# A change to a kernel

A Trainium2 kernel in raw Bass. Each change is traced through the code before it is run; then its result is given, and at the end why.

## The inputs

The reference program's inputs, by name, type and shape:

~~~text
x: float32 [32, 128, 512]
ctx_2048: float32 [32, 128, 512]
L0_attn_Wq: float32 [512, 512]
L0_attn_Wk: float32 [512, 512]
L0_attn_Wv: float32 [512, 512]
L0_attn_Wo: float32 [512, 512]
L0_xattn_gamma: float32 []
L0_ffn_w1: float32 [2048, 512]
L0_ffn_b1: float32 [2048]
L0_ffn_ln_g: float32 [2048]
L0_ffn_ln_b: float32 [2048]
L0_ffn_w2: float32 [512, 2048]
L0_ffn_b2: float32 [512]
~~~

## The kernel

This version passes the check below. Parts that the changes do not touch are left out, as marked.

~~~python
from contextlib import ExitStack
import concourse.bass as bass
import numpy as np
from concourse import mybir
F32 = mybir.dt.float32
F32R = mybir.dt.float32r
BF16 = mybir.dt.bfloat16
ALU = mybir.AluOpType
ACT = mybir.ActivationFunctionType
AX = mybir.AxisListType
P = 128
S = 128
D = 512
KC = D // P
NH = 16
DH = D // NH
HPC = P // DH
XH = 8
XD = S // XH
F = 2048
# ... lines 21 to 31 stand in the diff
def later(b):
    return not (isinstance(b, int) and b == 0)
def pipeline(eng, NB, depth, step, also=None):
# ... lines 35 to 42 left out
def self_attention(nc, NB, t_in, scratch):
    with ExitStack() as ctx:
        def sb(name, shape, dt=F32):
            return ctx.enter_context(nc.sbuf_tensor("a_" + name, shape, dt))
        def sem(name):
            return ctx.enter_context(nc.semaphore("a_" + name))
# ... lines 49 to 53 left out
        ident = sb("ident", [P, P])
# ... lines 55 to 71 left out
        smax = sb("smax", [P, NH])
        prob = sb("prob", [P, NH, P])
# ... lines 74 to 80 left out
        mv = sb("mv", [P, 2])
        vare = sb("vare", [P, 1])
# ... lines 83 to 93 stand in the diff
        const_ld = sem("const_ld")
        w_hi_done = sem("w_hi_done")
# ... lines 96 to 112 left out
        score_done = sem("score_done")
        smax_done = sem("smax_done")
        sub_done = sem("sub_done")
        exp_done = sem("exp_done")
# ... lines 117 to 119 left out
        av_done = sem("av_done")
# ... lines 121 to 130 left out
        x1_split = sem("x1_split")
        c_split = sem("c_split")
        pool_passed = sem("pool_passed")
        dve_passed = sem("dve_passed")
        CONSTS = 4 + HPC
        block = ctx.enter_context(nc.Block())
        @block.sync
        def _(sp):
            def load_weight(n, w):
                sp.dma_start(stage[n][:, :, :], t_in[w]).then_inc(w_ld[n], 16)
            def step(t, on):
                if on(0):
                    if later(t):
                        sp.wait_ge(xT_split, t)
                    sp.dma_start(xT[:, :], rows(t_in["xT"], t)).then_inc(xT_ld, 16)
# ... lines 146 to 171 stand in the diff
            for c, d in ((ident[:, :], t_in["ident"]), (ident_b[:, :], t_in["ident_b"]), (cos[:, :], t_in["cos"]),
                         (sin[:, :], t_in["sin"])):
                sp.dma_start(c, d).then_inc(const_ld, 16)
            for h in range(HPC):
                sp.dma_start(mask4[:, h, :], t_in["mask"]).then_inc(const_ld, 16)
# ... lines 177 to 186 left out
            sp.wait_ge(part_st, 16 * PARTS * NB)
            sp.wait_ge(cpart_st, 16 * PARTS * NB)
        @block.gpsimd
        def _(pool):
            pool.memset(neg_half[:, :], -0.5).then_inc(pool_const, 1)
            def copy(out, in_):
                pool.sem_inc(pool_passed, 1)
                return pool.tensor_scalar(out, in_, 1.0, 0.0, ALU.mult, ALU.add)
            def split_xT(b):
# ... lines 196 to 198 left out
                copy(xT_hi[:, :, :], xT[:, :].rearrange("p (c n) -> p c n", c=KC)).then_inc(xT_hi_done, 1)
                pool.wait_ge(xT_hi_done, b + 1)
                pool.tensor_tensor(xT_lo[:, :, :], xT[:, :].rearrange("p (c n) -> p c n", c=KC),
                                   xT_hi[:, :, :].bitcast(F32), ALU.subtract).then_inc(xT_split, 1)
            def rope_q(b):
# ... lines 204 to 209 left out
                for e in range(2):
                    pool.tensor_tensor(s3[:, :, e:DH:2], q3[:, :, 1 - e:DH:2],
                                       sin[:, e:DH:2].unsqueeze(1).broadcast_to([P, NH, DH // 2]),
                                       ALU.mult).then_inc(q_rope, 1)
                pool.tensor_tensor(r3, q3, cos[:, :].unsqueeze(1).broadcast_to([P, NH, DH]),
# ... lines 215 to 228 stand in the diff
                    pool.wait_ge(x1_done, b)
                pool.tensor_tensor(rstd[:, :], vare[:, :], neg_half[:, :], ALU.pow).then_inc(rstd_done, 1)
            def split_x1(b):
# ... lines 232 to 243 stand in the diff
                if on(1):
                    split_ctx(t - 1)
# ... lines 246 to 251 left out
            pool.wait_ge(const_ld, 16 * CONSTS)
            pipeline(pool, NB, 3, step)
        @block.scalar
        def _(act):
            for n in (1, 0, 2, 3):
                act.wait_ge(w_ld[n], 16)
                dst = w_hi[:, :, n * D:(n + 1) * D] if n < 3 else wo_hi[:, :, :]
                act.activation(dst, stage[n][:, :, :], ACT.Copy).then_inc(w_hi_done, 1)
            def query(b):
# ... lines 261 to 263 left out
                act.activation(q_raw[:, :], q_ps[:, :], ACT.Copy).then_inc(q_raw_done, 1)
            def values(b):
                act.wait_ge(proj_done, 3 * b + 3)
                if later(b):
                    act.wait_ge(av_done, 2 * b)
                else:
                    act.wait_ge(rden_done, 1)
                act.activation(v1[:, :, 0:DH], v_ps[:, :].rearrange("p (h d) -> p h d", h=NH),
                               ACT.Copy).then_inc(v_done, 1)
            def k_transposed(b):
                act.wait_ge(tr_done, 2 * b + 1)
                if later(b):
                    act.wait_ge(score_done, 4 * b)
                for j in range(HPC):
                    lo, hi = DH * j, DH * (j + 1)
                    last = act.activation(kT[lo:hi, :, j, :],
                                          k_ps[lo:hi, :].rearrange("p (c n) -> p c n", c=KC), ACT.Copy)
                last.then_inc(trT_done, 1)
            def q_transposed(b):
                act.wait_ge(tr_done, 2 * b + 2)
                if later(b):
                    act.wait_ge(score_done, 4 * b)
                act.activation(qT[:, :, :], q_ps[:, :].rearrange("p (c n) -> p c n", c=KC),
                               ACT.Copy).then_inc(trT_done, 1)
            def exponentials(b, g):
                act.wait_ge(sub_done, 4 * b + 2 * g + 2)
                act.activation(prob[:, 8 * g:8 * g + 8, :], prob[:, 8 * g:8 * g + 8, :], ACT.Exp,
                               scale=float(1.0 / np.sqrt(np.float32(DH)))).then_inc(exp_done, 1)
            def prob_transposed(b, g):
                act.wait_ge(pT_done, 4 * b + g + 1)
                if g == 0 and later(b):
                    act.wait_ge(av_done, 2 * b - 1)
                act.activation(probT[:, 4 * g:4 * g + 4, :], bank[g][:, :].rearrange("p (h n) -> p h n", h=4),
                               ACT.Copy).then_inc(pT_act, 1)
            def out_high(b):
# ... lines 299 to 301 left out
                act.activation(oT_hi[:, :, :], o_ps[:, :].rearrange("p (c n) -> p c n", c=KC),
                               ACT.Copy).then_inc(oT_hi_done, 1)
# ... lines 304 to 320 left out
        def _(dve):
            dve.memset(kT[:, :, :, :].rearrange("p c j n -> p (c j n)"), 0.0).then_inc(k_rope, 1)
            dve.memset(v1[:, :, :].rearrange("p h d -> p (h d)"), 1.0).then_inc(rden_done, 1)
            for done, n in enumerate((1, 0, 2, 3)):
# ... lines 325 to 327 left out
                dve.tensor_tensor(lo, stage[n][:, :, :], hi.bitcast(F32), ALU.subtract).then_inc(w_lo_done, 1)
            def rope_k(b):
# ... lines 330 to 335 left out
                for e in range(2):
                    dve.tensor_tensor(s3[:, :, e:DH:2], k3[:, :, 1 - e:DH:2],
                                      sin[:, e:DH:2].unsqueeze(1).broadcast_to([P, NH, DH // 2]),
                                      ALU.mult).then_inc(k_rope, 1)
                dve.tensor_tensor(c3, k3, cos[:, :].unsqueeze(1).broadcast_to([P, NH, DH]),
                                  ALU.mult).then_inc(k_rope, 1)
                dve.wait_ge(k_rope, 4 * b + 4)
                dve.tensor_tensor(k_rot[:, :], k_cos[:, :], k_sin[:, :], ALU.add).then_inc(k_rope, 1)
            def out_low(b):
                dve.wait_ge(oT_hi_done, b + 1)
                dve.tensor_tensor(oT_lo[:, :, :], o_ps[:, :].rearrange("p (c n) -> p c n", c=KC),
                                  oT_hi[:, :, :].bitcast(F32), ALU.subtract).then_inc(oT_lo_done, 1)
            def maxima(b, g):
                dve.wait_ge(score_done, 4 * b + g + 1)
                dve.tensor_reduce(smax[:, 4 * g:4 * g + 4], bank[g][:, :].rearrange("p (h n) -> p h n", h=4), AX.X,
                                  ALU.max).then_inc(smax_done, 1)
            def shift(b, g):
# ... lines 353 to 355 left out
                dve.tensor_tensor(prob[:, 4 * g:4 * g + 4, :], bank[g][:, :].rearrange("p (h n) -> p h n", h=4),
                                  smax[:, 4 * g:4 * g + 4].unsqueeze(2).broadcast_to([P, 4, P]),
                                  ALU.subtract).then_inc(sub_done, 1)
            def residual(b):
# ... lines 360 to 363 left out
                dve.tensor_tensor(x1_sum[:, :], v_ps[:, :], x[:, :], ALU.add).then_inc(sum_done, 1)
            def statistics(b):
# ... lines 366 to 368 left out
                dve.sem_inc(dve_passed, 1)
                dve.bn_aggr(mv[:, :], bn[:, :]).then_inc(stat_done, 1)
                dve.wait_ge(stat_done, 3 * b + 2)
                dve.tensor_scalar(vare[:, :], mv[:, 1:2], EPS, None, ALU.add).then_inc(stat_done, 1)
            def norm_x1(b):
# ... lines 374 to 380 stand in the diff
                dve.wait_ge(pT_done, 4 * b + g + 1)
                if g == 2 and later(b):
                    dve.wait_ge(av_done, 2 * b)
                dve.tensor_copy(probT[:, 4 * g:4 * g + 4, :],
                                bank[g][:, :].rearrange("p (h n) -> p h n", h=4)).then_inc(pT_dve, 1)
            def normalise(b, g):
                av = (o_ps, bank[0])[g]
                a3 = av[:, 0:8 * (DH + 1)].rearrange("p (h d) -> p h d", h=8)
                dve.wait_ge(av_done, 2 * b + 1 + g)
# ... lines 390 to 393 left out
                dve.tensor_tensor(o[:, 8 * g:8 * g + 8, :], a3[:, :, 0:DH],
                                  rden[:, 8 * g:8 * g + 8].unsqueeze(2).broadcast_to([P, 8, DH]),
                                  ALU.mult).then_inc(o_done, 1)
# ... lines 397 to 423 left out
            dve.wait_ge(const_ld, 16 * CONSTS)
            pipeline(dve, NB, 2, step)
        @block.tensor
        def _(pe):
# ... lines 428 to 434 left out
            def project(b, n):
# ... lines 436 to 447 left out
                cols = slice(n * D, (n + 1) * D)
                triple(ps[:, :], xT_hi, xT_lo, w_hi[:, :, cols], w_lo[:, :, cols]).then_inc(proj_done, 1)
            def transpose(b, src, dst, ready, at):
                pe.wait_ge(ready, at)
                for c in range(KC):
                    last = pe.transpose(dst[:, c * P:(c + 1) * P], src[:, c * P:(c + 1) * P], ident[:, :])
                last.then_inc(tr_done, 1)
            def scores(b, c):
# ... lines 456 to 466 left out
                pe.matmul(bank[c][:, :], ident_b[:, :], mask4[:, :, :].rearrange("p j n -> p (j n)"),
                          start=False, stop=True).then_inc(score_done, 1)
            def transpose_out(b):
                pe.wait_ge(o_done, 2 * b + 2)
                for c in range(KC):
                    last = pe.transpose(o_ps[:, c * P:(c + 1) * P],
                                        o[:, c * HPC:(c + 1) * HPC, :].rearrange("p h d -> p (h d)"), ident[:, :])
# ... lines 474 to 484 left out
            def transpose_prob(b, g):
                pe.wait_ge(exp_done, 2 * b + g // 2 + 1)
                for h in range(4 * g, 4 * g + 4):
                    last = pe.transpose(bank[g][:, (h % 4) * P:(h % 4 + 1) * P], prob[:, h, :], ident[:, :])
                last.then_inc(pT_done, 1)
            def attend(b, g):
# ... lines 491 to 501 left out
                last.then_inc(av_done, 1)
# ... lines 503 to 532 left out
                    transpose_prob(t - 1, 2)
            pe.wait_ge(const_ld, 16 * CONSTS)
# ... lines 535 to 573 stand in the diff
        cT_ld = sem("cT_ld")
        vT_done = sem("vT_done")
        score_done = sem("score_done")
        exp_done = sem("exp_done")
        max_score = sem("max_score")
        max_done = sem("max_done")
        mt_done = sem("mt_done")
        neg_done = sem("neg_done")
        part_done = sem("part_done")
        max_ld = [[sem(f"max_ld{p}{g}") for g in range(2)] for p in range(2)]
        av_done = sem("av_done")
        heads_done = sem("heads_done")
        heads_st = [sem(f"heads_st{g}") for g in range(2)]
        den_ld = sem("den_ld")
        rden_done = sem("rden_done")
        rden_st = sem("rden_st")
# ... lines 590 to 596 stand in the diff
        def before(s, p):
            return (s + p - 1, 1 - p)
# ... lines 599 to 603 left out
            pair(NB // 2 - 1, False, True)
        @block.sync
# ... lines 606 to 620 stand in the diff
                sp.wait_ge(heads_done, 2 * b + g + 1)
                sp.dma_start(scratch["heads"][bass.ds(b * (2 * P) + g * P, P), :], heads[g][:, :]).then_inc(
                    heads_st[g], 16)
            def load_den(b):
                for g in range(2):
                    sp.wait_ge(heads_st[g], 16 * b + 16)
                    src = scratch["heads"][bass.ds(b * (2 * P) + g * P, P), :].rearrange(
                        "(h r) q -> h r q", r=2 * XD)[:, XD, :]
                    sp.dma_start(den[64 * g:64 * (g + 1), :], src).then_inc(den_ld, 16)
# ... lines 630 to 635 stand in the diff
            load_stacks(0, 0, 1)
            load_cT(0)
            for g in range(2):
                load_stacks(0, 1, g)
            def load_weights(m, c):
                cols = slice(c * F, (c + 1) * F)
                sp.dma_start(ffn_stage[m][:, cols], t_in[("w1T", "w2T")[m]][:, cols]).then_inc(ffn_ld[m], 16)
            def step(s, p, first, last, load, weights=((), ())):
# ... lines 644 to 646 left out
                    load_cT(t + 1)
                if not first:
# ... lines 649 to 655 stand in the diff
                if not first:
# ... lines 657 to 663 stand in the diff
            def pair(s, first, last):
                weights = [((), ()), ((), ())]
# ... lines 666 to 676 left out
                sp.wait_ge(heads_st[g], 16 * NB)
            sp.wait_ge(rden_st, 16 * NB)
# ... lines 679 to 721 stand in the diff
                store_max(s, p, 1, first=first)
                if not last:
                    values(*after(s, p), first=first)
                    store_max(*after(s, p), 0)
            def pair(s, first, last):
                step(s, 0, first, False)
                step(s, 1, False, last)
            pairs(pool, pair)
# ... lines 730 to 776 stand in the diff
                dve.wait_ge(rden_done, 2 * b + 2)
                if not first:
                    dve.wait_ge(rden_st, 16 * b)
# ... lines 780 to 797 stand in the diff
                            dve.tensor_reduce(ffn_abs[:, m, c:c + 1], ffn_stage[m][:, c * F:(c + 1) * F], AX.X,
                                              ALU.add, apply_absolute_value=True).then_inc(ffn_sums, 1)
# ... lines 800 to 804 left out
            dve.wait_ge(ffn_sums, 2 * KC)
        @block.tensor
# ... lines 807 to 875 stand in the diff
        def sb(name, shape, dt=F32):
            return ctx.enter_context(nc.sbuf_tensor("c_" + name, shape, dt))
        def sem(name):
            return ctx.enter_context(nc.semaphore("c_" + name))
# ... lines 880 to 884 left out
        ones = sb("ones", [P, P])
# ... lines 886 to 894 left out
        x1 = sb("x1", [P, D])
# ... lines 896 to 942 left out
        h_ps = [ctx.enter_context(nc.psum_tensor(f"c_h{i}", [P, D], F32)) for i in range(N1)]
        xqT_ps = ctx.enter_context(nc.psum_tensor("c_xqT_ps", [P, 2 * D], BF16))
        hqT_ps = [ctx.enter_context(nc.psum_tensor(f"c_hqT_ps{i}", [P, 2 * D], BF16)) for i in range(2)]
        y_ps = ctx.enter_context(nc.psum_tensor("c_y_ps", [P, D], F32))
        const_ld = sem("const_ld")
# ... lines 948 to 1001 left out
        def _(sp):
# ... lines 1003 to 1008 left out
            def step(t, on):
                if on(0):
                    if later(t):
                        sp.wait_ge(x2_sum_done, t)
                    src = scratch["heads"][bass.ds(t * (2 * P), 2 * P), :].rearrange(
                        "(h r) q -> h r q", r=2 * XD)[:, 0:XD, :]
                    sp.dma_start(head[:, :], src).then_inc(up_ld, 16)
                    src = scratch["rden"][bass.ds(t * XH, XH), :].unsqueeze(1).broadcast_to([XH, XD, D])
# ... lines 1017 to 1034 left out
        def _(pool):
            pool.memset(neg_half[:, :], -0.5).then_inc(pool_const, 1)
            pool.memset(magic[:, :], ROUND).then_inc(pool_const, 1)
            def unshift(m, c):
                dst = (w1 if m == 0 else w2)[:, :, :].rearrange("p a b -> p (a b)")
# ... lines 1040 to 1108 left out
        def _(act):
            act.wait_ge(pool_const, 2)
            def scale(m, c):
                if c == 0:
                    act.wait_ge(w_red, 3 * m + 3)
                part = stage[m][:, c * F:(c + 1) * F]
                act.activation(part, part, ACT.Identity, bias=magic[:, 0:1],
                               scale=w_scale[:, m:m + 1]).then_inc(w_scaled, 1)
# ... lines 1117 to 1127 left out
            def normalise(b):
# ... lines 1129 to 1131 left out
                act.activation(h_norm[:, :], h_act[:, :], ACT.Identity, bias=mid_bias[:, 0:1],
                               scale=mid_rstd[:, 0:1]).then_inc(norm_done, 1)
# ... lines 1134 to 1138 left out
            def round_h(b):
# ... lines 1140 to 1142 left out
                act.activation(hq_f[:, :], h_ln[:, :], ACT.Identity, bias=magic[:, 0:1],
                               scale=dn_q[:, 0:1]).then_inc(hq_f_done, 1)
# ... lines 1145 to 1185 left out
        def _(dve):
# ... lines 1187 to 1193 left out
            def clip(m, c):
                part = stage[m][:, c * F:(c + 1) * F]
# ... lines 1196 to 1285 left out
            def quantise_x2(b):
# ... lines 1287 to 1291 left out
                dve.tensor_scalar(xq[:, :], xq_f[:, :], ROUND, 127.0, ALU.subtract, ALU.min).then_inc(xq_done, 1)
            def x2_norm(b):
# ... lines 1294 to 1297 left out
                dve.tensor_scalar(x2[:, :], x2_sum[:, :], up_mv[:, 0:1], up_rstd[:, 0:1], ALU.subtract,
                                  ALU.mult).then_inc(x2_done, 1)
            def final_norm(b):
# ... lines 1301 to 1303 left out
                dve.tensor_scalar(result[:, :], y_sum[:, :], dn_mv[:, 0:1], dn_rstd[:, 0:1], ALU.subtract,
                                  ALU.mult).then_inc(result_done, 1)
            def quantise_h(b):
# ... lines 1307 to 1309 left out
                dve.tensor_scalar(hq[:, :], hq_f[:, :], ROUND, 127.0, ALU.subtract, ALU.min).then_inc(hq_done, 1)
# ... lines 1311 to 1364 left out
        def _(pe):
            pe.wait_ge(const_ld, 16 * CONSTS)
            for m in range(2):
                pe.wait_ge(w_red, 3 * m + 1)
                pe.matmul(y_ps[:, m:m + 1], ones[:, :], w_sum[:, m:m + 1], start=True, stop=True).then_inc(w_tot, 1)
            def transpose_h(b, g):
# ... lines 1371 to 1373 left out
                for c in range(8):
                    at = (8 * g + c) * P
                    last = pe.transpose(hqT_ps[g][:, c * P:(c + 1) * P], hq[:, at:at + P], ident_b[:, :])
# ... lines 1377 to 1417 left out
def decoder_layer(nc, NB, t_in, out):
    def dram(name, shape, dt=F32):
# ... lines 1420 to 1427 stand in the diff
    self_attention(nc, NB, t_in, {"x1": x1, "x_part": x_part, "c_part": c_part})
    with ExitStack() as ctx:
        stage = [ctx.enter_context(nc.sbuf_tensor(f"stage{m}", [P, KC * F], F32)) for m in range(2)]
        w_abs = ctx.enter_context(nc.sbuf_tensor("w_abs", [P, 2, KC], F32))
        cross_attention(nc, NB, t_in, {"x_part": x_part, "c_part": c_part, "heads": heads, "rden": per_part},
                        stage, w_abs)
        feed_forward(nc, NB, t_in, {"heads": heads, "rden": rden, "x1": x1, "x2": x2}, stage, w_abs, out)
def tables():
# ... lines 1436 to 1440 left out
    return {
        "cos": np.repeat(cos, 2, axis=1).astype(np.float32),
        "sin": np.stack([-sin, sin], axis=-1).reshape(S, DH).astype(np.float32),
        "ident": np.eye(P, dtype=np.float32),
        "ident_b": bf16(np.eye(P)),
        "mask": bf16(np.where(np.tril(np.ones((P, P), bool)), 0.0, MASKED)),
        "ones": np.ones((P, P), np.float32),
    }
def kernel(**inputs):
# ... lines 1450 to 1452 left out
    x, ctx = a["x"], a["ctx_2048"]
    NB = x.shape[0]
# ... lines 1455 to 1458 left out
    arrays = {
        "x": np.ascontiguousarray(x).reshape(NB * P, D), "xT": features_first(x),
        "ctx": np.ascontiguousarray(ctx).reshape(NB * P, D), "ctxT": features_first(ctx),
# ... lines 1462 to 1477 left out
~~~

## The check

Each version is built for the chip and then run in the instruction-level simulator with its race detector on. The run must end, and the outputs must be finite and agree with the reference within bounds. A version can fail by a data race, a semaphore race, a deadlock, NaN or inf, wrong values, a read of memory that it has not written, or a refusal by the build. The simulator fills memory that was never written with NaN and refuses most reads of bytes that still belong to an earlier tile. The race detector takes semaphore waits and drains, with what follows from them, as order. Queue order serves between TensorE's matmuls and transposes, except in the row-tile case below; on another engine it does not order a compute instruction's write after an earlier compute instruction's read, whatever the distance. It also counts as data races, when nothing orders them, two engines on one PSUM bank and 32-partition quadrant, reads included; two matmuls from different row tiles of one tiling mode into one bank and quadrant; and two Pool instructions in which different Q7 cores both read or both write the same 16 partitions, the cores being counted from each operand's start partition. A wait on an engine's compute instruction covers its earlier compute instructions. Most reads of SBUF or PSUM bytes last written under another tensor's name are refused, padding included.

## Change 1, to the kernel above

~~~diff
--- before.py
+++ after.py
@@ -21,11 +21,12 @@
 FC = F // P
 EPS = 1e-5
 MASKED = -1e30
-PARTS = 3
-X_PARTS = ((0, 3), (48, 2), (80, 1))
-C_PARTS = (0, 0, 0, 1, 1, 2)
-STACK = XD * len(C_PARTS)
+PARTS = 2
+X_BANDS = ((0, 0, 1), (1, 0, 2))
+C_BANDS = ((0, 0, 2), (2, 0, 1))
+STACK = 3 * XD
 ROWS = STACK + PARTS
+HALF = P // 2
 ROUND = 12582912.0
 def rows(ap, b, n=P):
     return ap[bass.ds(b * n, n), :]
@@ -83,11 +84,9 @@
         neg_half = sb("neg_half", [P, 1])
         rstd = sb("rstd", [P, 1])
         x1 = sb("x1", [P, D])
-        x1_part = sb("x1_part", [P, PARTS, D], BF16)
-        x1_rest = sb("x1_rest", [P, D])
+        x1_part = sb("x1_part", [P, PARTS, D], F32R)
         c_in = sb("c_in", [P, D])
-        c_part = sb("c_part", [P, PARTS, D], BF16)
-        c_rest = sb("c_rest", [P, D])
+        c_part = sb("c_part", [P, PARTS, D], F32R)
         bank = [ctx.enter_context(nc.psum_tensor(f"a_bank{i}", [P, D], F32)) for i in range(8)]
         v_ps, q_ps, k_ps, o_ps = bank[4], bank[5], bank[6], bank[7]
         w_ld = [sem(f"w_ld{n}") for n in range(4)]
@@ -146,26 +145,26 @@
                 if on(1):
                     b = t - 1
                     if later(b):
-                        sp.wait_ge(c_split, 4 * b)
+                        sp.wait_ge(c_split, 2 * b)
                     sp.dma_start(c_in[:, :], rows(t_in["ctx"], b)).then_inc(c_ld, 16)
                 if on(2):
                     b = t - 2
                     if later(b):
                         sp.wait_ge(sum_done, b)
                     sp.dma_start(x[:, :], rows(t_in["x"], b)).then_inc(x_ld, 16)
-                    sp.wait_ge(c_split, 4 * b + 4)
+                    sp.wait_ge(c_split, 2 * b + 2)
                     for j in range(PARTS):
                         dst = scratch["c_part"][bass.ds(b * PARTS * P + j * P, P), :]
-                        sp.dma_start(dst.rearrange("(d h) q -> h d q", h=XH), c_part[:, j, :]).then_inc(
+                        sp.dma_start(dst.rearrange("(d h) q -> h d q", h=XH), c_part[:, j, :].bitcast(F32)).then_inc(
                             cpart_st, 16)
                 if on(3):
                     b = t - 3
                     sp.wait_ge(x1_done, b + 1)
                     sp.dma_start(rows(scratch["x1"], b), x1[:, :]).then_inc(x1_st, 16)
-                    sp.wait_ge(x1_split, 4 * b + 4)
+                    sp.wait_ge(x1_split, 2 * b + 2)
                     for j in range(PARTS):
                         dst = scratch["x_part"][bass.ds(b * PARTS * P + j * P, P), :]
-                        sp.dma_start(dst.rearrange("(d h) q -> h d q", h=XH), x1_part[:, j, :]).then_inc(
+                        sp.dma_start(dst.rearrange("(d h) q -> h d q", h=XH), x1_part[:, j, :].bitcast(F32)).then_inc(
                             part_st, 16)
             load_weight(1, "wkT")
             step(0, lambda k: k == 0)
@@ -215,14 +214,10 @@
                                    ALU.mult).then_inc(q_rope, 1)
                 pool.wait_ge(q_rope, 4 * b + 3)
                 pool.tensor_tensor(q_rot[:, :], q_rot[:, :], q_sin[:, :], ALU.add).then_inc(q_rope, 1)
-            def split3(src, part, rest, s, b):
+            def split2(src, part, s, b):
                 copy(part[:, 0, :], src).then_inc(s, 1)
-                pool.wait_ge(s, 4 * b + 1)
-                pool.tensor_tensor(rest, src, part[:, 0, :], ALU.subtract).then_inc(s, 1)
-                pool.wait_ge(s, 4 * b + 2)
-                copy(part[:, 1, :], rest).then_inc(s, 1)
-                pool.wait_ge(s, 4 * b + 3)
-                pool.tensor_tensor(part[:, 2, :], rest, part[:, 1, :], ALU.subtract).then_inc(s, 1)
+                pool.wait_ge(s, 2 * b + 1)
+                pool.tensor_tensor(part[:, 1, :], src, part[:, 0, :].bitcast(F32), ALU.subtract).then_inc(s, 1)
             def power(b):
                 pool.wait_ge(stat_done, 3 * b + 3)
                 if later(b):
@@ -232,12 +227,12 @@
                 pool.wait_ge(x1_done, b + 1)
                 if later(b):
                     pool.wait_ge(part_st, 16 * PARTS * b)
-                split3(x1[:, :], x1_part, x1_rest[:, :], x1_split, b)
+                split2(x1[:, :], x1_part, x1_split, b)
             def split_ctx(b):
                 pool.wait_ge(c_ld, 16 * b + 16)
                 if later(b):
                     pool.wait_ge(cpart_st, 16 * PARTS * b)
-                split3(c_in[:, :], c_part, c_rest[:, :], c_split, b)
+                split2(c_in[:, :], c_part, c_split, b)
             def step(t, on):
                 if on(0):
                     split_xT(t)
@@ -374,7 +369,7 @@
                 dve.wait_ge(rstd_done, b + 1)
                 if later(b):
                     dve.wait_ge(x1_st, 16 * b)
-                    dve.wait_ge(x1_split, 4 * b)
+                    dve.wait_ge(x1_split, 2 * b)
                 dve.tensor_scalar(x1[:, :], x1_sum[:, :], mv[:, 0:1], rstd[:, 0:1], ALU.subtract,
                                   ALU.mult).then_inc(x1_done, 1)
             def prob_transposed(b, g):
@@ -535,39 +530,35 @@
             pipeline(pe, NB, 2, step)
 def cross_attention(nc, NB, t_in, scratch, ffn_stage, ffn_abs):
     XG = XH // 2
+    PAIRS = XH * KC // 2
     UNITS = XH * KC
-    MT = 1
-    E_BANK = [u % 3 for u in range(UNITS)]
-    M_BANK = 2 * [0, 1, 2, 0, 2, 0, 2, 0, 1, 2, 0, 1, 2, 0, 1, 2]
-    M_BANK[16:20] = [0, 1, 2, 0]
-    def last_user(banks, u):
-        v = u - 1
-        while banks[v % UNITS] != banks[u]:
-            v -= 1
-        return v
+    STEPS = XH
+    def half(e, n=ROWS):
+        return slice(HALF * e, HALF * e + n)
+    def bank_of(k):
+        return k % 3
     with ExitStack() as ctx:
         def sb(name, shape, dt=F32):
             return ctx.enter_context(nc.sbuf_tensor("b_" + name, shape, dt))
         def sem(name):
             return ctx.enter_context(nc.semaphore("b_" + name))
-        xs = [[sb(f"xs{p}{g}", [ROWS, XG, D], BF16) for g in range(2)] for p in range(2)]
-        cs = [[sb(f"cs{p}{g}", [ROWS, XG, D], BF16) for g in range(2)] for p in range(2)]
+        xs = [[sb(f"xs{p}{g}", [P, 2, D], F32R) for g in range(2)] for p in range(2)]
+        cs = [[sb(f"cs{p}{g}", [P, 2, D], F32R) for g in range(2)] for p in range(2)]
         ident = sb("ident", [P, P])
         cT_in = sb("cT_in", [P, KC, S])
         vT = [sb(f"vT{p}", [P, KC, XH, 2 * XD]) for p in range(2)]
         prob = [sb(f"prob{i}", [P, D]) for i in range(8)]
-        smax = [sb(f"smax{g}", [P, XG * KC]) for g in range(2)]
+        smax = [sb(f"smax{g}", [P, 2, 2, KC]) for g in range(2)]
         neg_max = [sb(f"neg_max{g}", [XG * KC, P]) for g in range(2)]
-        max_part = [sb(f"max_part{g}", [XG * KC, PARTS, P], BF16) for g in range(2)]
-        max_rest = [sb(f"max_rest{g}", [XG * KC, P]) for g in range(2)]
+        max_part = [sb(f"max_part{g}", [XG * KC, PARTS, P], F32R) for g in range(2)]
         heads = [sb(f"heads{g}", [P, D]) for g in range(2)]
         den = sb("den", [P, XH * D // P])
         rcp = sb("rcp", [P, XH * D // P])
         gamma = sb("gamma", [P, 1])
         rden = sb("rden", [P, XH * D // P])
+        m_ps = [ctx.enter_context(nc.psum_tensor(f"b_m{i}", [P, 2, D], F32)) for i in range(2)]
         e_ps = [ctx.enter_context(nc.psum_tensor(f"b_e{i}", [P, D], F32)) for i in range(3)]
-        m_ps = [ctx.enter_context(nc.psum_tensor(f"b_m{i}", [P, D], F32)) for i in range(3)]
-        av_ps = [ctx.enter_context(nc.psum_tensor(f"b_av{g}", [P, D], F32)) for g in range(2)]
+        av_ps = ctx.enter_context(nc.psum_tensor("b_av", [P, D], F32))
         const_ld = sem("const_ld")
         ones_done = sem("ones_done")
         stack_ld = [[sem(f"stack_ld{p}{g}") for g in range(2)] for p in range(2)]
@@ -590,7 +581,8 @@
         pool_passed = sem("pool_passed")
         ffn_ld = [sem(f"ffn_ld{m}") for m in range(2)]
         ffn_sums = sem("ffn_sums")
-        STACK_LOADS = len(X_PARTS) + len(C_PARTS)
+        STACK_LOADS = 2 * (len(X_BANDS) + len(C_BANDS))
+        MAX_LOADS = 2 * PARTS
         block = ctx.enter_context(nc.Block())
         def after(s, p):
             return s + p, 1 - p
@@ -606,15 +598,19 @@
         def _(sp):
             def load_stacks(s, p, g):
                 b = 2 * s + p
-                def part_rows(src, first, n):
-                    return src[bass.ds(b * (PARTS * P) + first * P, n * P), :].rearrange(
-                        "(r h) q -> r h q", h=XH)[:, g * XG:(g + 1) * XG, :]
-                for at, n in X_PARTS:
-                    sp.dma_start(xs[p][g][at:at + n * XD, :, :], part_rows(scratch["x_part"], 0, n)).then_inc(
-                        stack_ld[p][g], 16)
-                for band, part in enumerate(C_PARTS):
-                    sp.dma_start(cs[p][g][band * XD:(band + 1) * XD, :, :],
-                                 part_rows(scratch["c_part"], part, 1)).then_inc(stack_ld[p][g], 16)
+                def part_rows(src, e, part, n):
+                    rows_of = src[bass.ds(b * (PARTS * P) + part * P, n * P), :].rearrange(
+                        "(r h) q -> r h q", h=XH)
+                    return rows_of[:, XG * g + 2 * e:XG * g + 2 * e + 2, :]
+                for e in range(2):
+                    for band, part, n in X_BANDS:
+                        at = HALF * e + XD * band
+                        sp.dma_start(xs[p][g][at:at + n * XD, :, :].bitcast(F32),
+                                     part_rows(scratch["x_part"], e, part, n)).then_inc(stack_ld[p][g], 16)
+                    for band, part, n in C_BANDS:
+                        at = HALF * e + XD * band
+                        sp.dma_start(cs[p][g][at:at + n * XD, :, :].bitcast(F32),
+                                     part_rows(scratch["c_part"], e, part, n)).then_inc(stack_ld[p][g], 16)
             def load_cT(b):
                 sp.dma_start(cT_in[:, :, :].rearrange("p c n -> p (c n)"), rows(t_in["ctxT"], b)).then_inc(cT_ld, 16)
             def store_heads(b, g):
@@ -630,6 +626,7 @@
             def store_rden(b):
                 sp.wait_ge(rden_done, 2 * b + 3)
                 sp.dma_start(scratch["rden"][bass.ds(b * P, P), :], rden[:, :]).then_inc(rden_st, 16)
+            sp.wait_ge(ones_done, 4)
             load_stacks(0, 0, 0)
             sp.dma_start(ident[:, :], t_in["ident"]).then_inc(const_ld, 16)
             sp.dma_start(gamma[:, :], t_in["gamma"].partition_broadcast(P)).then_inc(const_ld, 16)
@@ -649,7 +646,7 @@
                     store_heads(t - 1, 1)
                     load_den(t - 1)
                 if load:
-                    sp.wait_ge(score_done, UNITS * t + UNITS // 2)
+                    sp.wait_ge(score_done, PAIRS * t + PAIRS // 2)
                     load_stacks(s + 1, p, 0)
                 for m, c in weights[0]:
                     load_weights(m, c)
@@ -657,7 +654,7 @@
                     store_rden(t - 1)
                 store_heads(t, 0)
                 if load:
-                    sp.wait_ge(score_done, UNITS * t + UNITS)
+                    sp.wait_ge(score_done, PAIRS * t + PAIRS)
                     load_stacks(s + 1, p, 1)
                 for m, c in weights[1]:
                     load_weights(m, c)
@@ -679,43 +676,47 @@
         @block.gpsimd
         def _(pool):
             n = 0
-            for ones in (*(c[STACK:ROWS, :, :].rearrange("r h q -> r (h q)") for half in cs for c in half),
-                         *(v[:, :, :, XD:2 * XD] for v in vT)):
-                pool.memset(ones, 1.0).then_inc(ones_done, 1)
+            for e in range(2):
+                for g in range(2):
+                    pool.memset(cs[0][g][HALF * e + 32:HALF * (e + 1), :, :].bitcast(F32), 1.0).then_inc(ones_done, 1)
+                    n += 1
+                    pool.wait_ge(ones_done, n)
+            for e in range(2):
+                for g in range(2):
+                    pool.memset(cs[1][g][HALF * e + 32:HALF * (e + 1), :, :].bitcast(F32), 1.0).then_inc(ones_done, 1)
+                    n += 1
+                    pool.wait_ge(ones_done, n)
+            for v in vT:
+                pool.memset(v[:, :, :, XD:2 * XD], 1.0).then_inc(ones_done, 1)
                 n += 1
                 pool.wait_ge(ones_done, n)
             def values(s, p, first=False):
                 b = 2 * s + p
                 pool.wait_ge(cT_ld, 16 * b + 16)
                 if not first:
-                    pool.wait_ge(av_done, XH * (b - 1))
+                    pool.wait_ge(av_done, STEPS * (b - 1))
                 pool.sem_inc(pool_passed, 1)
                 pool.tensor_scalar(vT[p][:, :, :, 0:XD], cT_in[:, :, :].rearrange("p c (h d) -> p c h d", h=XH),
                                    1.0, 0.0, ALU.mult, ALU.add).then_inc(vT_done, 1)
             def store_max(s, p, g, first=False):
-                at = 8 * (2 * s + p) + 4 * g
+                at = 4 * (2 * s + p) + 2 * g
                 pool.wait_ge(neg_done, 2 * (2 * s + p) + g + 1)
                 if not first:
                     s_before, p_before = before(s, p)
-                    pool.wait_ge(max_ld[p_before][g], 16 * PARTS * s_before + 16 * PARTS)
+                    pool.wait_ge(max_ld[p_before][g], 16 * MAX_LOADS * s_before + 16 * MAX_LOADS)
                 pool.sem_inc(pool_passed, 1)
                 pool.tensor_scalar(max_part[g][:, 0, :], neg_max[g][:, :], 1.0, 0.0, ALU.mult, ALU.add).then_inc(
                     part_done, 1)
                 pool.wait_ge(part_done, at + 1)
-                pool.tensor_tensor(max_rest[g][:, :], neg_max[g][:, :], max_part[g][:, 0, :], ALU.subtract).then_inc(
-                    part_done, 1)
+                pool.tensor_tensor(max_part[g][:, 1, :], neg_max[g][:, :], max_part[g][:, 0, :].bitcast(F32),
+                                   ALU.subtract).then_inc(part_done, 1)
                 pool.wait_ge(part_done, at + 2)
                 pool.sem_inc(pool_passed, 1)
-                pool.tensor_scalar(max_part[g][:, 1, :], max_rest[g][:, :], 1.0, 0.0, ALU.mult, ALU.add).then_inc(
-                    part_done, 1)
-                pool.wait_ge(part_done, at + 3)
-                pool.tensor_tensor(max_part[g][:, 2, :], max_rest[g][:, :], max_part[g][:, 1, :],
-                                   ALU.subtract).then_inc(part_done, 1)
-                pool.wait_ge(part_done, at + 4)
-                pool.sem_inc(pool_passed, 1)
-                for j in range(PARTS):
-                    pool.dma_start(xs[p][g][STACK + j:STACK + j + 1, :, :].rearrange("r h q -> r (h q)"),
-                                   max_part[g][:, j, :]).then_inc(max_ld[p][g], 16)
+                for e in range(2):
+                    for j in range(PARTS):
+                        row = HALF * e + STACK + j
+                        pool.dma_start(xs[p][g][row:row + 1, :, :].rearrange("r h q -> r (h q)").bitcast(F32),
+                                       max_part[g][2 * KC * e:2 * KC * (e + 1), j, :].bitcast(F32)).then_inc(max_ld[p][g], 16)
             values(0, 0, first=True)
             store_max(0, 0, 0, first=True)
             def step(s, p, first, last):
@@ -730,47 +731,47 @@
         @block.scalar
         def _(act):
             def copy_heads(b, g, first=False):
-                act.wait_ge(av_done, XH * b + KC * (g + 1))
+                act.wait_ge(av_done, STEPS * b + KC * (g + 1))
                 if not first:
                     act.wait_ge(heads_st[g], 16 * b)
-                act.activation(heads[g][:, :], av_ps[g][:, :], ACT.Copy).then_inc(heads_done, 1)
-            def negate_max(b, g, first=False):
+                act.activation(heads[g][:, :], av_ps[:, :], ACT.Copy).then_inc(heads_done, 1)
+            def evict_max(b, g, first=False):
                 act.wait_ge(mt_done, 2 * b + g + 1)
                 if not first:
-                    act.wait_ge(part_done, 8 * b + 4 * g - 4)
-                act.activation(neg_max[g][:, :], m_ps[MT][0:XG * KC, 0:P], ACT.Copy, scale=-1.0).then_inc(
-                    neg_done, 1)
+                    act.wait_ge(part_done, 4 * b + 2 * g - 2)
+                act.activation(neg_max[g][:, :], m_ps[0][0:XG * KC, 0, 0:P], ACT.Copy).then_inc(neg_done, 1)
             def step(t, first, second=False, last=False):
-                for n in range(XH):
+                for n in range(STEPS):
                     for j in range(XG):
-                        u = XG * n + j
-                        act.wait_ge(score_done, UNITS * t + u + 1)
+                        k = XG * n + j
+                        if j % 2 == 0:
+                            act.wait_ge(score_done, PAIRS * t + k // 2 + 1)
                         if j == 0 and not (first and n < 2):
-                            act.wait_ge(av_done, XH * t + n - 1)
-                        act.activation(prob[u % 8][:, :], e_ps[E_BANK[u]][:, :], ACT.Exp, scale=0.25).then_inc(
+                            act.wait_ge(av_done, STEPS * t + n - 1)
+                        act.activation(prob[k % 8][:, :], e_ps[bank_of(k)][:, :], ACT.Exp, scale=0.25).then_inc(
                             exp_done, 1)
                     if n == 0:
-                        negate_max(t, 1, first=first)
+                        evict_max(t, 1, first=first)
                     if n == 4 and not last:
-                        negate_max(t + 1, 0)
-                    if n == 1 and not first:
+                        evict_max(t + 1, 0)
+                    if n == 0 and not first:
                         copy_heads(t - 1, 1, first=second)
-                    if n == 5:
+                    if n == 4:
                         copy_heads(t, 0, first=first)
             def pair(s, first, last):
                 step(2 * s, first)
                 step(2 * s + 1, False, second=first, last=last)
-            negate_max(0, 0, first=True)
+            evict_max(0, 0, first=True)
             pairs(act, pair)
             copy_heads(NB - 1, 1)
         @block.vector
         def _(dve):
-            def unit_max(b, u):
-                h, qc = divmod(u, KC)
-                at = (h % XG) * KC + qc
-                dve.wait_ge(max_score, UNITS * b + u + 1)
-                dve.tensor_reduce(smax[h // XG][:, at:at + 1], m_ps[M_BANK[u]][:, :], AX.X, ALU.max).then_inc(
-                    max_done, 1)
+            def pair_max(b, u):
+                slot, qc = divmod(u, KC)
+                g, j = divmod(slot, 2)
+                dve.wait_ge(max_score, PAIRS * b + u + 1)
+                dve.tensor_reduce(smax[g][:, :, j, qc], m_ps[u % 2][:, :, :], AX.X, ALU.max,
+                                  negate=True).then_inc(max_done, 1)
             def reciprocals(b, first=False):
                 dve.wait_ge(den_ld, 32 * b + 32)
                 dve.reciprocal(rcp[:, :], den[:, :]).then_inc(rden_done, 1)
@@ -780,18 +781,18 @@
                 dve.tensor_scalar(rden[:, :], rcp[:, :], gamma[:, 0:1], None, ALU.mult).then_inc(rden_done, 1)
             dve.memset(rcp[:, :], 0.0).then_inc(rden_done, 1)
             dve.wait_ge(rden_done, 1)
-            for u in range(UNITS):
-                unit_max(0, u)
+            for u in range(PAIRS):
+                pair_max(0, u)
             dve.wait_ge(const_ld, 32)
             def step(s, p, first, second, last):
                 t = 2 * s + p
-                for n in range(XH):
+                for n in range(STEPS):
                     if not last:
-                        for j in range(XG):
-                            unit_max(t + 1, XG * n + j)
+                        for j in range(2):
+                            pair_max(t + 1, 2 * n + j)
                     if n == 5 and not first:
                         reciprocals(t - 1, first=second)
-                    if last and n in (0, XH - 1):
+                    if last and n in (0, STEPS - 1):
                         m = min(n, 1)
                         dve.wait_ge(ffn_ld[m], 16 * KC)
                         for c in range(KC):
@@ -807,69 +808,77 @@
         def _(pe):
             def max_unit(s, p, u, first=False, after_mt=None):
                 b = 2 * s + p
-                h, qc = divmod(u, KC)
-                g, j = divmod(h, XG)
-                if u % (UNITS // 2) == 0:
+                slot, qc = divmod(u, KC)
+                g, j = divmod(slot, 2)
+                if u % (PAIRS // 2) == 0:
                     pe.wait_ge(stack_ld[p][g], 16 * STACK_LOADS * s + 16 * STACK_LOADS)
-                user = last_user(M_BANK, u)
-                if user >= 0 or not first:
-                    pe.wait_ge(max_done, UNITS * b + user + 1)
+                if not (first and u < 2):
+                    pe.wait_ge(max_done, PAIRS * b + u - 1)
                 if after_mt is not None:
                     pe.wait_ge(neg_done, after_mt)
-                pe.matmul(m_ps[M_BANK[u]][:, :], xs[p][g][0:STACK, j, qc * P:(qc + 1) * P], cs[p][g][0:STACK, j, :],
-                          start=True, stop=True).then_inc(max_score, 1)
-            def transpose_max(s, p, g, beside=None):
-                pe.wait_ge(max_done, UNITS * (2 * s + p) + UNITS // 2 * (g + 1))
-                if beside is not None:
-                    pe.wait_ge(max_done, beside)
-                pe.transpose(m_ps[MT][0:XG * KC, 0:P], smax[g][:, :], ident[:, :]).then_inc(mt_done, 1)
+                for e in range(2):
+                    last = pe.matmul(m_ps[u % 2][:, e, :], xs[p][g][half(e, STACK), j, qc * P:(qc + 1) * P],
+                                     cs[p][g][half(e, STACK), j, :], start=True, stop=True)
+                last.then_inc(max_score, 1)
+            def transpose_max(s, p, g, beside):
+                pe.wait_ge(max_done, beside)
+                pe.transpose(m_ps[0][0:XG * KC, 0, 0:P], smax[g][:, :, :, :].rearrange("p e b c -> p (e b c)"),
+                             ident[:, :]).then_inc(mt_done, 1)
             def products(s, p, n, first=False):
                 b = 2 * s + p
                 g, lc = divmod(n, KC)
                 pe.wait_ge(exp_done, UNITS * b + XG * n + XG)
                 if n == 0:
                     pe.wait_ge(vT_done, b + 1)
-                if lc == 0 and not first:
-                    pe.wait_ge(heads_done, 2 * b + g - 1)
-                for j in range(XG):
-                    last = pe.matmul(av_ps[g][2 * XD * j:2 * XD * (j + 1), :], vT[p][:, lc, XG * g + j, :],
-                                     prob[(XG * n + j) % 8][:, :], start=(lc == 0), stop=(lc == KC - 1))
+                if lc == 0 and not (first and g == 0):
+                    pe.wait_ge(heads_done, 2 * b + g)
+                for h in range(XG):
+                    e, j = divmod(h, 2)
+                    last = pe.matmul(av_ps[2 * XD * h:2 * XD * (h + 1), :], vT[p][:, lc, XG * g + h, :],
+                                     prob[(XG * n + 2 * j + e) % 8][:, :], start=(lc == 0), stop=(lc == KC - 1))
                 last.then_inc(av_done, 1)
+            def score_unit(s, p, u, first):
+                t = 2 * s + p
+                n, j = divmod(u, 2)
+                g, lc = divmod(n, KC)
+                if u % (PAIRS // 2) == 0:
+                    pe.wait_ge(max_ld[p][g], 16 * MAX_LOADS * s + 16 * MAX_LOADS)
+                if u >= 1:
+                    pe.wait_ge(exp_done, UNITS * t + 2 * u - 1)
+                elif not first:
+                    pe.wait_ge(exp_done, UNITS * t)
+                for e in range(2):
+                    last = pe.matmul(e_ps[bank_of(2 * u + e)][:, :], cs[p][g][half(e), j, lc * P:(lc + 1) * P],
+                                     xs[p][g][half(e), j, :], start=True, stop=True)
+                last.then_inc(score_done, 1)
             def step(s, p, first, second, last):
                 t = 2 * s + p
-                for n in range(XH):
-                    g, lc = divmod(n, KC)
-                    if lc == 0:
-                        pe.wait_ge(max_ld[p][g], 16 * PARTS * s + 16 * PARTS)
-                    for j in range(XG):
-                        u = XG * n + j
-                        user = last_user(E_BANK, u)
-                        if user >= 0 or not first:
-                            pe.wait_ge(exp_done, UNITS * t + user + 1)
-                        pe.matmul(e_ps[E_BANK[u]][:, :], cs[p][g][:, j, lc * P:(lc + 1) * P], xs[p][g][:, j, :],
-                                  start=True, stop=True).then_inc(score_done, 1)
+                for n in range(STEPS):
+                    for j in range(2):
+                        u = 2 * n + j
+                        score_unit(s, p, u, first)
                         if not last:
-                            after_mt = {8: 2 * t + 2, 24: 2 * t + 3}.get(u)
+                            after_mt = {2: 2 * t + 2, 10: 2 * t + 3}.get(u)
                             max_unit(*after(s, p), u, after_mt=after_mt)
                     if n == 0:
-                        transpose_max(s, p, 1, beside=None if last else UNITS * (t + 1) + 2)
+                        transpose_max(s, p, 1, PAIRS * (t + 1) + (0 if last else 1))
                     if n == 4 and not last:
-                        transpose_max(*after(s, p), 0, beside=UNITS * (t + 1) + 18)
+                        transpose_max(*after(s, p), 0, PAIRS * (t + 1) + 9)
                     if n:
                         products(s, p, n - 1, first=first)
                     elif not first:
-                        products(*before(s, p), XH - 1)
+                        products(*before(s, p), STEPS - 1)
             def pair(s, first, last):
                 step(s, 0, first, False, False)
                 step(s, 1, False, first, last)
-            for u in range(UNITS):
-                max_unit(0, 0, u, first=True, after_mt=1 if u == 24 else None)
-                if u == 19:
-                    pe.wait_ge(const_ld, 32)
-                    transpose_max(0, 0, 0, beside=18)
-            pe.wait_ge(ones_done, 6)
+            pe.wait_ge(ones_done, 10)
+            pe.wait_ge(const_ld, 32)
+            for u in range(PAIRS):
+                max_unit(0, 0, u, first=True, after_mt=1 if u == 10 else None)
+                if u == 9:
+                    transpose_max(0, 0, 0, 9)
             pairs(pe, pair)
-            products(NB // 2 - 1, 1, XH - 1)
+            products(NB // 2 - 1, 1, STEPS - 1)
 def feed_forward(nc, NB, t_in, scratch, stage, w_abs, out):
     N1 = F // D
     with ExitStack() as ctx:
@@ -1420,8 +1429,8 @@
         return nc.dram_tensor(name, shape, dt, kind="Internal").ap()
     x1 = dram("scratch_x1", [NB * P, D])
     x2 = dram("scratch_x2", [NB * P, D])
-    x_part = dram("scratch_x_part", [NB * PARTS * P, D], BF16)
-    c_part = dram("scratch_c_part", [NB * PARTS * P, D], BF16)
+    x_part = dram("scratch_x_part", [NB * PARTS * P, D])
+    c_part = dram("scratch_c_part", [NB * PARTS * P, D])
     heads = dram("scratch_heads", [NB * 2 * P, D])
     rden = dram("scratch_rden", [NB * XH, D])
     per_part = rden.rearrange("r (c q) -> (r c) q", q=XH * D // P)
~~~

### Trace

1. Hunks in order.
- Constants: PARTS 2, X_BANDS, C_BANDS, STACK 48, ROWS 50, HALF 64.
- Self-attention buffers: x1_part and c_part become F32R [P,2,D]; x1_rest and c_rest go.
- SP waits on c_split and x1_split go from 4 to 2 per block; the stores bitcast to F32.
- split3 becomes split2; the DVE x1_split wait becomes 2*b.
- Cross attention: xs and cs are [P,2,D] F32R; smax is [P,2,2,KC]; m_ps is two 2-bank tensors, e_ps three banks, av_ps one bank.
- STACK_LOADS is recomputed and MAX_LOADS is new.
- load_stacks works per half; a new SP wait on ones_done; score_done is counted in pairs.
- Pool memsets, store_max; ACT evict_max and copy_heads; DVE pair_max; the PE units.
- x_part and c_part in DRAM become F32.

2. Split counts. split2 increments twice per block: the copy, then the subtract after `pool.wait_ge(s, 2 * b + 1)`. For b=0 the values are 1 and 2, and SP waits for 2*b+2 = 2. At b=1, DVE waits for x1_split 2 before rewriting x1, and both reads of block 0 are then over. Stores remain PARTS per block, matching `16 * PARTS * b`. These close.

3. Band contents. x rows are hi, hi, lo (part 0 n=1 at band 0; part 0 n=2 at band 1). c rows are hi, lo (n=2 at band 0), then hi. The product is xh·ch + xh·cl + xl·ch. A part row is part*128 + d*8 + h, so "(r h)" gives r = part*16+d, and the heads chosen are 4g+2e and 4g+2e+1. The DMAs are F32 on both sides through bitcast, so an SP queue needs no cast. The values are right.

4. PSUM space: m_ps 4 banks, e_ps 3, av_ps 1, total 8. It fits. SBUF: xs and cs take 4 KiB each, eight of them 32 KiB; both stages take 64 KiB; vT 8, prob 16, heads 4 and small items. That is far below the limit.

5. Do the row tiles collide in one bank? In max_unit, e=0 (partitions 0-47) writes m_ps[u%2] bank 0 and e=1 (64-111) writes bank 1, always distinct. In score_unit, k=2u and 2u+1 go to k%3. Unit 0 uses banks 0 and 1; unit 1 uses 2 and 0. Bank 0 changes row tile there, after `pe.wait_ge(exp_done, UNITS * t + 2 * u - 1)` = 1, the exp of k=0. For u=15 the banks are 0 and 1, last used by k=27 and 28, and the wait for 29 covers both. For u=0 of the next step, `UNITS * t` covers all 32. This is ordered.

6. m_ps reuse. max_unit u waits for max_done 16b+u-1, which is the reader of u-2. The transpose at n=0 waits for 16(t+1)+1, so u=0 is read; u=2 then waits for neg_done 2t+2, which is evict (t,1). At n=4 the transpose waits for +9, and u=10 waits for 2t+3, which is evict (t+1,0). At startup u=9 triggers the transpose with 9 and u=10 waits for 1. For the last step, +0 is all of t. ACT, DVE and PE never meet on one bank.

7. smax layout. `smax[g][:, :, j, qc]` receives [P,2], negated. Transposed rows are 8e+4j+qc. store_max sends rows 8e..8e+7, 1024 values, to row 64e+48+j of xs, read as (h q). The order agrees. part_done counts 2 per store: at = 4b+2g, and evict_max waits for 4b+2g-2, the previous use of that g. MAX_LOADS is 4 and four DMAs are issued.

8. av_ps sharing. Does a deadlock arise? products(4) waits for heads_done 2t+1. ACT does copy_heads(t,0) after the exps of n=4, waiting for av_done 8t+4, which products(3) gives in PE step n=4. PE step 5 unit 11 waits for exp k=20, behind that copy, already satisfiable. At n=0 the copy (t-1,1) waits for products(7) of the preceding block, issued in the same PE step; products(0) waits for heads_done 2t. There is no cycle. prob indexing (4n+2j+e) matches e_ps order k = 4n+2j+e, and vT takes head 4g+2e+j.

9. Stack reloading. SP waits for score_done 16t+8 and 16t+16 before refilling groups 0 and 1 of the same p; the max units of t were in the previous step. The refill writes rows 0-47 and 64-111 only; the ones in rows 48-49 and 112-113 stay. This holds.

10. Who writes the ones, and against what? Pool runs `pool.memset(cs[0][g][HALF * e + 32:HALF * (e + 1), :, :].bitcast(F32), 1.0)` four times, bringing ones_done to 4. It then does the same for cs[1], values 5 to 8, then vT, 9 and 10. The range begins at row 32 (96 for e=1), while band 2 of C_BANDS, `(2, 0, 1)`, loads rows 32-47 (96-111). Memset and load therefore write the same bytes, unlike the old code, whose memset covered `STACK:ROWS` only. Order is needed.

11. SP has `sp.wait_ge(ones_done, 4)`, then load_stacks(0,0,0), ident, gamma, load_stacks(0,0,1), load_cT(0), and `load_stacks(0, 1, g)` for both g. For cs[0] the wait for 4 covers every memset. For cs[1] it covers none: those are 5 to 8. load_stacks contains no wait, and neither does load_cT. The printed lines run without a gap from the hunk to that loop.

12. Could another chain order them? Pool waits only for its own ones_done up to 10, not for stack_ld. PE's `pe.wait_ge(ones_done, 10)` and its stack_ld waits order readers, not the two writers. SP is not held by PE there. So the DMA write of cs[1][g] rows 32-47 and 96-111 and the Pool memset of the same bytes are unordered. If a memset lands last, c_hi becomes 1.0 for odd block 1, giving wrong values; on any schedule nothing orders the pair.

13. Remaining legality. Start partitions 0, 32, 64 and 96 are used; matmul operands share partitions 0 or 64, K is 48 or 50, N is 512. The tensor_reduce has one PSUM input across two banks. Nothing printed is refused. The Trainium skill does not say how the builder treats an F32R operand filled through an F32 view, so that stays a small residual.

14. Weighing: counts, banks and layouts hold. The one fault is the SP wait for 4 where cs[1] needs 8, a write-write overlap present on every schedule in the semaphore order. The forecast is a data race on cs[1] at the start of cross attention.

Verdict before the run: it fails with a data race (chance of passing: 5 in 100).

### Result

The version failed with a data race.

~~~text
RaceCondition: Single-core race (core 0)
WRITE(b_cs10) without proper synchronization with prior op WRITE(b_cs10) which is Pool instruction #363, but this WRITE is only synchronized with Pool instructions through #362. The current op is SDMA packets on HWDGE queue of SP (qSPDynamicHW) engines 0,1,2,3,4,5,6,7,8,9,10,11,12,13,14,15 (#290 on engine 0).
Prior Instruction I-1718 :  PL Memset wait:S[b_ones_done]>=4 out=[dt.float32@b_cs10_set+32768:[[1024, 32], [1, 1024]]] mode=Const constant=1065353216  update:S[b_ones_done]++1
Current Instruction I-1383 :  SP DMACopy out=[dt.float32@b_cs10_set+32768:[[1024, 16], [1, 1024]]] in=[dt.float32@scratch_c_part_set+131072:[[4096, 16], [1, 1024]]] queue=qSPDynamicHW mode=Copy oob_is_err=True cce_op=AluOpType.bypass single_packet=False ant_dge_precooked=True  update:S[b_stack_ld10]+=16
~~~

## Trying a fix

Steps 10 to 12 found it: Pool #363, the `cs[1][0]` memset waiting for `b_ones_done` 4, is unordered with SP's load of `b_cs10` from row 32. A wait for 8 is needed before the block 1 loads; placed there, block 0 keeps its wait for 4.

~~~diff
--- before.py
+++ after.py
@@ -633,4 +633,5 @@
             load_stacks(0, 0, 1)
             load_cT(0)
+            sp.wait_ge(ones_done, 8)
             for g in range(2):
                 load_stacks(0, 1, g)
~~~

Pool raises `ones_done` to 8 only after all four memsets of `cs[1]`, so both block 1 loads then follow every memset on rows 32 to 63 and 96 to 127. Those memsets wait only for `ones_done` itself, so SP cannot deadlock there. The bank, `max_done` and `heads_done` counts close when recounted. What remains is a second fault in left-out lines or a value bound under F32R that the race hid; a pass is the likelier end. Chance of passing: 88 in 100.

The patched version passed the check.

The run confirms that the wait for 8 closes the reported race and that no second fault stood behind it in the check; the patched version was not run on a chip. It cures the fault. The block 1 loads into `xs[1]`, which no memset touches, are also held. Raising the first wait to 8 would serve too, but would hold block 0 as well.

## Why change 1 failed

The rule is the check's: only semaphore waits and drains, with what follows from them, order a DMA write against a Pool write. The passing kernel's block 1 loads did not wait for the `cs[1]` memsets either, but its memset took `c[STACK:ROWS, :, :]`, rows 96 to 98, and the loads rows 0 to 95. The Trainium skill's architecture overview calls unsynchronised concurrent access to the same memory a real hazard.

On a chip. A late memset would leave 1.0 in that band; not run.

The trace in hindsight. Steps 10 to 12 decided it, and what they say of the order holds. Step 13's "K is 48 or 50" is true of the score and max matmuls only: those in `products` take `vT` and `prob` over all 128 partitions, so their K is 128, which changes nothing in the verdict. Step 12's "c_hi becomes 1.0" holds for the band 2 copy only; band 0 keeps its own high part, so the size of the error is open and not run. The patched version answers step 13's doubt over F32R operands filled through an F32 view only for the DMAs and memsets that fill `xs` and `cs` here, as far as the build and the simulator go.

To carry over. When a memset covers rows that a DMA then loads, count for each buffer which memset increments the issuing engine's wait covers before its load, not only for the first buffers.
